# A change to a kernel

A Trainium2 kernel in raw Bass. Each change is traced through the code before it is run; then its result is given, and at the end why.

## The inputs

From the reference program:

~~~python
kernel_name = 'mk_conv_preact_d1_conv_nchw768_r2_e411df'
_drawn_inputs = setup_inputs
def setup_inputs(seed: int=0):
    np.random.seed(seed)
    _w = jnp.asarray
    def _rec_inputs():
        import jax
        import jax.numpy as jnp
        _gk = jax.random.key(seed)
        x = -0.0002221 + 1 * jax.random.normal(jax.random.fold_in(_gk, 1), (32, 384, 32, 32), jnp.float32)
        return x
    x = _rec_inputs()
    def _L0_conv_setup():
        import jax, jax.numpy as jnp
        import numpy as np
        DIM = 384
        HEADS = 12
        B, C, H, W = (32, DIM, 32, 32)
        key = jax.random.key(seed)
        k1, k2, k3, k4 = jax.random.split(key, 4)
        x = jax.random.normal(k1, (B, C, H, W), dtype=jnp.float32)
        scale = 1.0 / np.sqrt(DIM)
        qkv_w = jax.random.normal(k2, (DIM, DIM), dtype=jnp.float32) * scale
        temp = jnp.ones((HEADS, 1), dtype=jnp.float32)
        out_w = jax.random.normal(k3, (DIM, DIM), dtype=jnp.float32) * scale
        out_b = jax.random.normal(k4, (DIM,), dtype=jnp.float32) * 0.01
        return {'x': x, 'qkv_w': qkv_w, 'temp': temp, 'out_w': out_w, 'out_b': out_b}
    _L0_conv_all = _L0_conv_setup()
    _L0_conv_in = {k: v for k, v in _L0_conv_all.items() if k in ('qkv_w', 'temp', 'out_w', 'out_b')}
    del _L0_conv_all
    return {'x': x, 'L0_conv_qkv_w': _L0_conv_in['qkv_w'], 'L0_conv_temp': _L0_conv_in['temp'], 'L0_conv_out_w': _L0_conv_in['out_w'], 'L0_conv_out_b': _L0_conv_in['out_b']}
def setup_inputs(seed=0):
    import zlib
    import numpy as np
    out = dict(_drawn_inputs(seed))
    spreads = {'L0_conv_temp': (1.0, 0.6)}
    factors = {'L0_conv_out_b': 6.263}
    for name, (base, spread) in spreads.items():
        noise = np.random.default_rng([zlib.crc32(name.encode()), seed]).standard_normal(out[name].shape)
        drawn = base * np.exp(spread * noise) if base else spread * noise
        out[name] = jnp.asarray(drawn.astype(out[name].dtype))
    for name, factor in factors.items():
        out[name] = (out[name] * factor).astype(out[name].dtype)
    return out
~~~

## The kernel

This version passes the check below. Parts that the changes do not touch are left out, as marked.

~~~python
from contextlib import ExitStack
import concourse.bass as bass
from concourse import mybir
ALU = mybir.AluOpType
ACT = mybir.ActivationFunctionType
F32 = mybir.dt.float32
F32R = mybir.dt.float32r
AX_X = mybir.AxisListType.X
P = 128
GROUPS = 32
GN_EPS = 1e-5
NORM_FLOOR = 1e-12
SUM_FLOOR = 1e-8
SLOTS = 4
BANK = 512
QUAD = 32
(GN_MEASURED, GN_AGGREGATED, GN_LOGGED, GN_SEEDED, GN_SCALED, GN_RESIDUE, GN_ROOTED, GN_STEPS) = range(1, 9)
# ... lines 18 to 24 stand in the diff
TILE_STEPS = 5
class Image:
    def __init__(self, number, slot):
        self.number, self.slot = number, slot % SLOTS
    def __add__(self, n):
        return Image(self.number + n, self.slot + n)
    def __sub__(self, n):
        return self + -n
    def follows(self, n):
        return not isinstance(self.number, int) or self.number >= n
    def counts(self, each, more=0):
        return self.number * each + more
    def of(self, dram):
        known = isinstance(self.number, int)
        return dram[self.number] if known else dram[bass.ds(self.number, 1)].squeeze(0)
FIRST = Image(0, 0)
def conv_attention(nc, x, qkv_w, temp, out_w, out_b, y):
    B, C, H, W = x.shape
    N = H * W
    HEADS = temp.shape[0]
    D = C // HEADS
    T = C // P
    HPT = P // D
    HALVES = N // BANK
# ... lines 49 to 52 left out
    x_img = x.rearrange("b (p t) h w -> b p (t h w)", t=T)
    y_img = y.rearrange("b (p t) h w -> b p (t h w)", t=T)
    with ExitStack() as ctx:
        def sb(name, shape, dt=F32):
            return ctx.enter_context(nc.sbuf_tensor(name, shape, dt))
        def pb(name, shape):
            return ctx.enter_context(nc.psum_tensor(name, shape, F32))
        def sem(name):
            return ctx.enter_context(nc.semaphore(name))
        X = sb("X", [P, SLOTS, T * N])
        XN = sb("XN", [P, T, N])
        XH = sb("XH", [P, T, N], F32R)
        XL = sb("XL", [P, T, N], F32R)
        WV = sb("WV", [P, 2, T, N])
        WS = sb("WS", [P, 2, T, N])
        UH = sb("UH", [P, T, N], F32R)
        UL = sb("UL", [P, T, N], F32R)
        W1H = sb("W1H", [P, T, C], F32R)
        W1L = sb("W1L", [P, T, C], F32R)
        W2H = sb("W2H", [P, T, C], F32R)
        W2L = sb("W2L", [P, T, C], F32R)
        identity = sb("identity", [P, P])
        head_mask = sb("head_mask", [P, T, QUAD])
        ones = sb("ones", [P, P])
# ... lines 77 to 79 left out
        bias = sb("bias", [P, T])
# ... lines 81 to 95 left out
        sumsq = sb("sumsq", [P, T])
        inv = sb("inv", [P, 2, T])
        headsum = sb("headsum", [P, T, QUAD])
        smax = sb("smax", [P, BLOCKS])
# ... lines 100 to 106 stand in the diff
        pick = sb("pick", [P, T, HEADS])
        pi_tot = sb("pi_tot", [P, T])
        dots = sb("dots", [P, 4, T])
        stats_dram = nc.dram_tensor("stats_rows", [P, T * HALVES * 6], F32).ap()
        pi_dram = nc.dram_tensor("pi", [HEADS, BLOCKS * QUADS * (QUAD + 1)], F32).ap()
        acc = pb("acc", [P, T, N])
        spread_ps = pb("spread_ps", [P, 2, BANK])
        scores = spread_ps[:, 1]
        ST = scores[:, N // QUADS:2 * N // QUADS].rearrange("p (b h) -> p b h", h=QUAD)
        EX = scores[:, 0:BLOCKS * HEADS].rearrange("p (b h) -> p b h", h=HEADS)
# ... lines 117 to 123 stand in the diff
        w2_loaded = sem("w2_loaded")
        consts_loaded = sem("consts_loaded")
        masks_step = sem("masks_step")
        w2_mixed = sem("w2_mixed")
# ... lines 128 to 136 left out
        w2_lo = sem("w2_lo")
        mm_gn = sem("mm_gn")
        xh_read = sem("xh_read")
        gn_step = sem("gn_step")
        stats_written = sem("stats_written")
        stats_gathered = sem("stats_gathered")
        xn_done = sem("xn_done")
        xh_done = sem("xh_done")
        xl_done = sem("xl_done")
        m1_done = sem("m1_done")
        squared = sem("squared")
        w_kept = sem("w_kept")
        headsum_step = sem("headsum_step")
        scores_done = sem("scores_done")
        sm_step = sem("sm_step")
        exp_done = sem("exp_done")
        pi_written = [sem(f"pi_written_{t}") for t in range(T)]
# ... lines 154 to 164 stand in the diff
        y_done = sem("y_done")
        def turned(k):
            if k in (T, T + 1):
                return (scores, small)[k - T][:, 0:C]
            bank = k if k < T else T * HALVES - 1
            return acc[:, bank // HALVES, (bank % HALVES) * BANK:(bank % HALVES) * BANK + C]
# ... lines 171 to 173 left out
        mixed_w2 = WS[:, 1].rearrange("p t n -> p (t n)")[:, 0:T * C]
        def has(j):
            return not isinstance(j.number, int) or 0 <= j.number < B
# ... lines 177 to 187 stand in the diff
            return dots[:, 3, t:t + 1]
        def wait_weighed(eng, j, t):
            if by_tiles(j):
                eng.wait_ge(tile_step, tile_steps(j, t, TILE_STEPS))
            else:
                eng.wait_ge(u_step, j.counts(U_STEPS, ATTENDED + t + 1))
        def in_blocks(tile):
            return tile.rearrange("p (b n) -> p b n", n=QUAD)
        def norm_of(j):
            return norm[:, j.slot % 2, 0:1], norm[:, j.slot % 2, 1:2]
        def w_tile(j, t):
# ... lines 199 to 206 stand in the diff
            return X[:, j.slot, t * N:(t + 1) * N]
        def write_stats(eng, j):
            if has(j):
                eng.wait_ge(gn_step, j.counts(GN_STEPS, GN_MEASURED))
                if j.follows(BY_MATMUL + 1):
                    eng.wait_ge(stats_gathered, j.counts(16, -16 * BY_MATMUL))
                eng.dma_start(stats_dram, stats[:].rearrange("p k s -> p (k s)")).then_inc(stats_written, 16)
        def gather_stats(eng, j):
            if has(j):
                eng.wait_ge(gn_step, j.counts(GN_STEPS, GN_AGGREGATED - GN_STEPS))
# ... lines 217 to 220 left out
        def pipeline(eng, step, first, last):
            loop_first, loop_end = 2, B - 2
            assert (loop_end - loop_first) % SLOTS == 0
            for i in range(first, loop_first):
                step(Image(i, i))
            with eng.Fori(loop_first, loop_end - SLOTS + 1, SLOTS) as i:
                for k in range(SLOTS):
                    step(Image(i + k, loop_first + k))
            for i in range(loop_end, last + 1):
                step(Image(i, i))
        block = ctx.enter_context(nc.Block())
        @block.sync
        def _(sp):
            def load(j):
                if has(j):
# ... lines 236 to 243 stand in the diff
                load(Image(j, j))
            def store(j):
                if has(j):
                    sp.wait_ge(y_done, j.counts(T, T))
                    sp.dma_start(j.of(y_img), X[:, j.slot, :]).then_inc(y_stored, 16)
            def store_part(j, begin, end, finished):
                sp.wait_ge(y_done, j.counts(T, finished))
                columns = slice(begin, end)
                sp.dma_start(j.of(y_img)[:, columns], X[:, j.slot, columns]).then_inc(y_stored, 16)
            def spread_pi(j):
                if has(j):
                    sp.wait_ge(sm_step, j.counts(SM_STEPS, SM_STEPS))
                    tiles = range(1 if by_pe(j) else 0, T)
                    for t in tiles:
                        rows = pi_dram[t * HPT:(t + 1) * HPT].rearrange("h (b q n) -> q (h b) n", b=BLOCKS, q=QUADS)
                        sp.dma_start(rows, PIT[:, t, :]).then_inc(pi_written[t], 16)
# ... lines 260 to 264 left out
            def step(i):
# ... lines 266 to 278 left out
            last = Image(B - 1, B - 1)
# ... lines 280 to 285 left out
        def _(pool):
# ... lines 287 to 301 left out
            def step(i):
# ... lines 303 to 321 left out
        def _(act):
# ... lines 323 to 342 left out
            def u_hi(j, t):
                if has(j):
                    wait_weighed(act, j, t)
                    if j.follows(1):
                        act.wait_ge(m2_done, j.counts(T))
                        act.wait_ge(ul_done[t], j.counts(1))
                    act.activation(UH[:, t, :], w_tile(j, t), ACT.Copy).then_inc(uh_done, 1)
            def square_w(i, t):
                if has(i):
                    act.wait_ge(m1_done, i.counts(T, t + 1))
                    if i.follows(2):
                        act.wait_ge(u_step, i.counts(U_STEPS, t + 1 - 2 * U_STEPS))
                        act.wait_ge(scores_done, i.counts(1, -1))
                    if i.follows(1):
                        act.wait_ge(headsum_step, i.counts(HEADSUM_STEPS))
                    act.activation(square_tile(i, t), acc[:, t, :], ACT.Square,
                                   accum_out=sumsq[:, t:t + 1]).then_inc(squared, 1)
            def keep_w(i, t):
                if has(i):
                    act.wait_ge(m1_done, i.counts(T, t + 1))
                    if not i.follows(2) and i.follows(1):
                        act.wait_ge(w2_lo, T)
                    if i.follows(2):
                        act.wait_ge(uh_done, i.counts(T, t + 1 - 2 * T))
                        act.wait_ge(ul_done[t], i.counts(1, -1))
                    act.activation(w_tile(i, t), acc[:, t, :], ACT.Copy).then_inc(w_kept, 1)
            def normalise(j, t):
                if has(j):
                    rstd_j, shift_j = norm_of(j)
                    act.wait_ge(gn_step, j.counts(GN_STEPS, GN_STEPS))
                    act.wait_ge(xl_done, j.counts(T, t + 1 - T))
                    act.activation(XN[:, t, :], x_tile(j, t), ACT.Identity, bias=shift_j,
                                   scale=rstd_j).then_inc(xn_done, 1)
            def x_hi(j, t):
                if has(j):
                    rstd_j, shift_j = norm_of(j)
                    act.wait_ge(gn_step, j.counts(GN_STEPS, GN_STEPS))
                    if j.follows(1):
                        act.wait_ge(m1_done, j.counts(T))
                        act.wait_ge(xl_done, j.counts(T, t + 1 - T))
                    act.activation(XH[:, t, :], x_tile(j, t), ACT.Identity, bias=shift_j,
                                   scale=rstd_j).then_inc(xh_done, 1)
# ... lines 385 to 388 left out
            def widen_heads(j):
                act.wait_ge(heads_kept, pe_spread(j))
                if j.follows(1):
                    act.wait_ge(u_step, (j - 1).counts(U_STEPS, 1))
                act.activation(wide_heads(j).rearrange("p (b d h) -> p b d h", b=BLOCKS, d=D),
                               pi_heads[:].unsqueeze(2).to_broadcast([P, BLOCKS, D, HPT]), ACT.Copy)\
                    .then_inc(heads_widened, 1)
            def step(i):
# ... lines 397 to 406 left out
                keep_w(i, 2)
                normalise(i + 1, 0)
                x_hi(i + 1, 0)
                exponentials(i)
                normalise(i + 1, 1)
                x_hi(i + 1, 1)
                normalise(i + 1, 2)
# ... lines 414 to 419 stand in the diff
                keep_w(zero, 0)
                group_seeds(one)
# ... lines 422 to 467 stand in the diff
                columns1 = raw_w1.rearrange("p o (c k) -> p k o c", k=T)
                columns2 = mixed_w2.rearrange("p (m o c) -> p o m c", m=T, o=T)
                for k in ks:
                    for m in range(T):
                        raw = columns1[:, k, m, :] if k < T else columns2[:, k - T, m, :]
                        if k < T:
                            into = turned(k)[:, m * P:(m + 1) * P].rearrange("p (d h) -> p h d", h=HPT)
                        else:
                            into = turned(k)[:, m * P:(m + 1) * P]
                        last = pe.transpose(into, raw, identity[:])
                    last.then_inc(weights_turned, 1)
            def idle_turns(into, count):
                for _ in range(count):
                    pe.matmul(into, ones[:], ones[:], start=True, stop=True)
            def group_means(j):
                pe.wait_ge(groups_set, 2)
                pe.wait_ge(mm_gn, j.counts(MM_VARIANCES, MM_AGGREGATED))
                pe.matmul(small[:, 0:1], group_mean[:], part_mv[:, 0:1], start=True, stop=True).then_inc(mm_gn, 1)
            def group_variances(j):
                pe.wait_ge(mm_gn, j.counts(MM_VARIANCES, MM_SPREAD))
                pe.matmul(small[:, 1:2], group_mean[:], spread[:], start=True, stop=True).then_inc(mm_gn, 1)
            def term(out, m, left, right, n, k):
                w, r = left[n == 1], right[n == 2]
                for h in range(HALVES):
                    last = pe.matmul(out[:, h * BANK:(h + 1) * BANK], w[:, k, m * P:(m + 1) * P],
                                     r[:, k, h * BANK:(h + 1) * BANK], start=(n == 0 and k == 0),
                                     stop=(n == 2 and k == T - 1))
                return last
            def product(out, m, left, right, before, inside):
                order = [(n, k) for k in range(T) for n in (0, 1)] + [(2, k) for k in range(T)]
                for n, k in order:
# ... lines 499 to 501 left out
                    last = term(out, m, left, right, n, k)
# ... lines 503 to 505 left out
            def first_product(i, t):
                def before(n, k):
                    if t == 0 and n == 0:
                        pe.wait_ge(xh_done, i.counts(T, k + 1))
                    if t == 0 and n == 2:
                        pe.wait_ge(xl_done, i.counts(T, k + 1))
                if has(i):
                    acc_left(i - 2, t)
                    product(acc[:, t, :], t, (W1H, W1L), (XH, XL), before, {}).then_inc(m1_done, 1)
            def second_product(j, t, inside):
                def before(n, k):
                    if t == 0 and n == 0:
                        pe.wait_ge(uh_done, j.counts(T, k + 1))
                    if t == 0 and n == 2:
                        pe.wait_ge(ul_done[k], j.counts(1, 1))
                pe.wait_ge(squared, (j + 1).counts(T, t + 1))
                pe.wait_ge(w_kept, (j + 1).counts(T, t + 1))
                product(acc[:, t, :], t, (W2H, W2L), (UH, UL), before, inside).then_inc(m2_done, 1)
            def opening_product(i, order, between):
                for t, ns in order:
                    if ns == (0, 1) and i.follows(1):
# ... lines 527 to 532 stand in the diff
                            if t == 0 and n == 2:
                                pe.wait_ge(xl_done, i.counts(T, k + 1))
                            last = term(acc[:, t, :], t, (W1H, W1L), (XH, XL), n, k)
                        if t == T - 1 and ns == (0, 1):
                            last.then_inc(xh_read, 1)
                        elif ns == (2,) and k == T - 1:
                            last.then_inc(m1_done, 1)
                        for other in between.get((t, ns, k), ()):
                            other()
            def product_by_k(j):
# ... lines 543 to 563 stand in the diff
                pe.wait_ge(headsum_step, i.counts(HEADSUM_STEPS, HEADSUM_STEPS))
                pe.wait_ge(squared, i.counts(T, T))
                if i.follows(1):
                    pe.wait_ge(sm_step, i.counts(SM_STEPS))
                for t in range(T):
                    for q in range(QUADS):
                        block_q = square_tile(i, t).rearrange("p (b q r) -> p q b r", q=QUADS, r=QUAD)[:, q]
# ... lines 571 to 580 stand in the diff
                for b in range(BLOCKS):
                    last = pe.transpose(spread_ps[:].rearrange("p k n -> p (k n)")[:, b * P:(b + 1) * P],
                                        wide_heads(j)[:, b * P:(b + 1) * P], identity[:])
# ... lines 584 to 597 stand in the diff
            pe.matmul(temp_ps, ones[0:1, :], temp_row[0:1, :], start=True, stop=True).then_inc(temp_spread, 1)
            idle_turns(acc[:, T - 1, 0:P], IDLE_TURNS[0])
            group_means(FIRST)
# ... lines 601 to 603 left out
            group_variances(FIRST)
            turn_weights(range(1, T))
            idle_turns(acc[:, T - 1, 0:P], IDLE_TURNS[1])
            def turn_w2():
                pe.wait_ge(w2_mixed, 1)
                pe.wait_ge(temp_kept, 1)
                pe.wait_ge(gn_step, GN_AGGREGATED)
                turn_weights(range(T, 2 * T))
            hi, lo = (0, 1), (2,)
            pe.wait_ge(weights_lo, T)
            opening_product(FIRST, [(0, hi), (1, hi), (0, lo), (2, hi), (1, lo), (2, lo)],
# ... lines 615 to 628 stand in the diff
        @block.vector
        def _(dve):
            def at_channels(out, per_head):
                return dve.tensor_tensor(out, head_mask[:, :, 0:HEADS],
                                         per_head.unsqueeze(1).to_broadcast([P, T, HEADS]), ALU.mult)
            dve.memset(ones[:], 1.0).then_inc(ones_set, 1)
# ... lines 635 to 648 left out
            def group_stats(j, tiles):
                if not has(j):
                    return
                if j.follows(1):
                    dve.wait_ge(x_loaded, j.counts(16))
# ... lines 654 to 662 stand in the diff
            def part_moments(j):
                dve.wait_ge(gn_step, j.counts(GN_STEPS, GN_MEASURED))
                dve.bn_aggr(part_mv[:], stats[:].rearrange("p k s -> p (k s)")).then_inc(mm_gn, 1)
            def part_spreads(j):
                dve.wait_ge(mm_gn, j.counts(MM_VARIANCES, MM_MEANS))
                dve.tensor_scalar(offset[:], small[:, 0:1], part_mv[:, 0:1], None, ALU.subtract).then_inc(mm_gn, 1)
                dve.wait_ge(mm_gn, j.counts(MM_VARIANCES, MM_OFFSET))
                dve.tensor_scalar(spread[:], offset[:], offset[:], part_mv[:, 1:2], ALU.mult, ALU.add)\
                    .then_inc(mm_gn, 1)
            def moments_kept(j):
                dve.wait_ge(mm_gn, j.counts(MM_VARIANCES, MM_VARIANCES))
                dve.tensor_copy(group_mv[:], small[:, 0:2]).then_inc(gn_step, 1)
            def group_moments(j):
                if has(j):
                    dve.wait_ge(stats_gathered, j.counts(16, 16 - 16 * BY_MATMUL))
                    dve.memset(wait_cell[:], 0.0)
                    dve.bn_aggr(group_mv[:], gathered[:]).then_inc(gn_step, 1)
            def group_norm(j):
                if has(j):
                    rstd_j, shift_j = norm_of(j)
                    dve.wait_ge(gn_step, j.counts(GN_STEPS, GN_SEEDED))
                    dve.tensor_scalar(scaled[:], group_mv[:, 1:2], GN_EPS, seed[:], ALU.add, ALU.mult).then_inc(gn_step, 1)
                    dve.wait_ge(gn_step, j.counts(GN_STEPS, GN_SCALED))
                    dve.tensor_scalar(residue[:], scaled[:], seed[:], -3.0, ALU.mult, ALU.add).then_inc(gn_step, 1)
                    dve.wait_ge(gn_step, j.counts(GN_STEPS, GN_RESIDUE))
                    if j.follows(2):
                        dve.wait_ge(xn_done, j.counts(T, -T))
                        dve.wait_ge(xh_done, j.counts(T, -T))
                    dve.tensor_scalar(rstd_j, residue[:], -0.5, seed[:], ALU.mult, ALU.mult).then_inc(gn_step, 1)
                    dve.wait_ge(gn_step, j.counts(GN_STEPS, GN_ROOTED))
                    dve.tensor_scalar(shift_j, group_mv[:, 0:1], -1.0, rstd_j, ALU.mult, ALU.mult).then_inc(gn_step, 1)
            def normalise(j, t):
                rstd_j, shift_j = norm_of(j)
                dve.wait_ge(gn_step, j.counts(GN_STEPS, GN_STEPS))
# ... lines 697 to 702 stand in the diff
                dve.wait_ge(xh_read, j.counts(T, t + 1 - T))
                dve.wait_ge(xl_done, j.counts(T, t + 1 - T))
                dve.tensor_scalar(XH[:, t, :], x_tile(j, t), rstd_j, shift_j, ALU.mult, ALU.add).then_inc(xh_done, 1)
            def x_lo(j, t):
                dve.wait_ge(xn_done, j.counts(T, t + 1))
                dve.wait_ge(xh_done, j.counts(T, t + 1))
                dve.tensor_tensor(XL[:, t, :], XN[:, t, :], XH[:, t, :].bitcast(F32), ALU.subtract)\
                    .then_inc(xl_done, 1)
# ... lines 711 to 723 left out
            def softmax_shift(j):
# ... lines 725 to 730 left out
                link(dve.tensor_tensor(SE[:], ST[:, :, 0:HEADS],
                                       smax[:].unsqueeze(2).to_broadcast([P, BLOCKS, HEADS]), ALU.subtract),
                     follows=False)
            def softmax_divide(j):
                if not has(j):
                    return
                link = chain(sm_step, j.counts(SM_STEPS, SM_SHIFTED))
                dve.wait_ge(exp_done, j.counts(1, 1))
                link(dve.tensor_reduce(ssum[:], EX, AX_X, ALU.add))
                link(dve.reciprocal(srec[:], ssum[:]))
# ... lines 741 to 748 stand in the diff
                    for t in range(T):
                        if j.follows(2) or rows_moved(j, t) > 0:
                            dve.wait_ge(pi_written[t], rows_moved(j, t))
                link(dve.transpose(PIT[:, :, 0:QUAD], scores[:, P:P + HEADS * BLOCKS]))
                link(dve.tensor_reduce(PIT[:, :, QUAD], PIT[:, :, 0:QUAD], AX_X, ALU.add), follows=False)
            def dot(j, t):
                if has(j):
# ... lines 756 to 758 left out
                    dve.tensor_tensor_reduce(in_blocks(square_tile(j, t)), PIB[:, t, :, 0:QUAD],
                                             in_blocks(square_tile(j, t)), 1.0, 0.0,
                                             ALU.mult, ALU.add, dots[:, 0, t:t + 1]).then_inc(u_step, 1)
            def attention(j, k):
                total, dot_all, both, inverse = pi_tot[:], dots[:, 0], dots[:, 1], dots[:, 2]
# ... lines 764 to 775 left out
                done.then_inc(u_step, 1)
            def weigh(j, t):
                if has(j):
                    dve.wait_ge(u_step, j.counts(U_STEPS, ATTENDED))
                    dve.wait_ge(w_kept, j.counts(T, t + 1))
                    dve.scalar_tensor_tensor(in_blocks(w_tile(j, t)), in_blocks(w_tile(j, t)), dots[:, 3, t:t + 1],
                                             PIB[:, t, :, 0:QUAD], ALU.mult, ALU.mult).then_inc(u_step, 1)
            def attend_tile(j, t, within=()):
                total, dot_t, both, inverse = pi_tot[:, t:t + 1], dots[:, 0, t:t + 1], dots[:, 1, t:t + 1], dots[:, 2, t:t + 1]
                base = tile_steps(j, t, 0)
                if t == 0 and by_pe(j):
                    rows = spread_ps[:].rearrange("p k (b n) -> p (k b) n", n=QUAD)
                    dve.wait_ge(rows_spread, pe_spread(j))
# ... lines 789 to 796 stand in the diff
                    dot(j, t)
                    dve.tensor_reduce(total, PIB[:, t, :, QUAD], AX_X, ALU.add).then_inc(tile_step, 1)
                for other in within:
                    other()
                dve.wait_ge(tile_step, base + 1)
                dve.wait_ge(u_step, j.counts(U_STEPS, t + 1))
                dve.scalar_tensor_tensor(both, total, SUM_FLOOR, dot_t, ALU.add, ALU.add).then_inc(tile_step, 1)
                dve.wait_ge(tile_step, base + 2)
                dve.reciprocal(inverse, both).then_inc(tile_step, 1)
                dve.wait_ge(tile_step, base + 3)
                dve.scalar_tensor_tensor(scale_of(t), total, SUM_FLOOR, inverse, ALU.add, ALU.mult).then_inc(tile_step, 1)
                dve.wait_ge(tile_step, base + 4)
# ... lines 809 to 828 stand in the diff
                    finish_half(j, 2, h)
            def u_lo(j, t):
                if has(j):
                    dve.wait_ge(uh_done, j.counts(T, t + 1))
                    wait_weighed(dve, j, t)
                    if j.follows(1):
                        dve.wait_ge(m2_done, j.counts(T))
                    dve.tensor_tensor(UL[:, t, :], w_tile(j, t), UH[:, t, :].bitcast(F32),
                                      ALU.subtract).then_inc(ul_done[t], 1)
            def finish(j, t):
                if not has(j):
                    return
                dve.wait_ge(m2_done, j.counts(T, t + 1))
                dve.scalar_tensor_tensor(x_tile(j, t), acc[:, t, :], bias[:, t:t + 1], x_tile(j, t),
                                         ALU.add, ALU.add).then_inc(y_done, 1)
            def step(i):
# ... lines 845 to 859 left out
                group_norm(i + 1)
                u_lo(i - 1, 2)
                group_stats(i + 2, [0])
                softmax_shift(i)
# ... lines 864 to 871 stand in the diff
                              AX_X, ALU.add).then_inc(groups_set, 1)
            dve.wait_ge(groups_set, 1)
            dve.tensor_scalar(group_mean[:].rearrange("p (g k) -> p g k", k=PER_GROUP),
                              spans[:].unsqueeze(2).to_broadcast([P, P // PER_GROUP, PER_GROUP]),
                              1.0 / PER_GROUP, None, ALU.mult).then_inc(groups_set, 1)
            group_stats(FIRST, range(T))
            part_moments(FIRST)
            def head_columns(t):
                dve.tensor_reduce(head_mask[:, t, t * HPT:(t + 1) * HPT],
                                  identity[:].rearrange("p (d h) -> p h d", h=HPT), AX_X, ALU.add).then_inc(heads_set, 1)
# ... lines 882 to 890 left out
            dve.tensor_reduce(temp_o[:], pick[:], AX_X, ALU.add).then_inc(temp_kept, 1)
            group_norm(FIRST)
            weights_lower(range(T))
            for t in range(T):
                normalise(FIRST, t)
            for t in range(T - 1):
                x_lo(FIRST, t)
# ... lines 898 to 934 stand in the diff
    import numpy as _np
    import concourse.bacc as _bacc
    from concourse import mybir as _mybir
# ... lines 938 to 944 left out
    shape = arrays["in_x"].shape
# ... lines 946 to 949 left out
~~~

## The check

Each version is built for the chip and then run in the instruction-level simulator with its race detector on. The run must end, and the outputs must be finite and agree with the reference within bounds. A version can fail by a data race, a semaphore race, a deadlock, NaN or inf, wrong values, a read of memory that it has not written, or a refusal by the build. The simulator fills memory that was never written with NaN and refuses most reads of bytes that still belong to an earlier tile.

## Change 1, to the kernel above

~~~diff
--- before.py
+++ after.py
@@ -18,7 +18,7 @@
 MM_AGGREGATED, MM_MEANS, MM_OFFSET, MM_SPREAD, MM_VARIANCES = range(1, 6)
 BY_MATMUL = 3
 HEADSUM_STEPS = 3
-IDLE_TURNS = (6, 4, 8)
+IDLE_TURNS = (4, 4, 15)
 SM_SHIFTED, SM_STEPS = 3, 8
 ATTENDED = 3 + 4
 U_STEPS = ATTENDED + 3
@@ -100,7 +100,6 @@
         SE = sb("SE", [P, BLOCKS, HEADS])
         ssum = sb("ssum", [P, BLOCKS])
         srec = sb("srec", [P, BLOCKS])
-        pi_part = sb("pi_part", [P, HPT])
         pi_heads = sb("pi_heads", [P, BLOCKS, HPT])
         PIT = sb("PIT", [P, T, QUAD + 1])
         PIB = sb("PIB", [P, T, BLOCKS * QUADS, QUAD + 1])
@@ -117,7 +116,8 @@
         PI = scores[:, P:P + HEADS * BLOCKS].rearrange("p (h b) -> p h b", h=HEADS)
         small = spread_ps[:, 0]
         temp_ps = scores[:, C:C + HEADS]
-        first_loaded = [sem(f"first_loaded_{t}") for t in range(T)]
+        first_loaded = [sem(f"first_loaded_{k}") for k in range(T * HALVES)]
+        first_half = sem("first_half")
         x_loaded = sem("x_loaded")
         y_stored = sem("y_stored")
         w1_loaded = sem("w1_loaded")
@@ -154,11 +154,10 @@
         pi_spread = [sem(f"pi_spread_{t}") for t in range(T)]
         u_step = sem("u_step")
         tile_step = sem("tile_step")
-        tile_held = sem("tile_held")
         heads_kept = sem("heads_kept")
         heads_widened = sem("heads_widened")
         rows_spread = sem("rows_spread")
-        totals_spread = sem("totals_spread")
+        totals_kept = sem("totals_kept")
         uh_done = sem("uh_done")
         ul_done = [sem(f"ul_done_{t}") for t in range(T)]
         m2_done = sem("m2_done")
@@ -177,11 +176,11 @@
         def by_tiles(j):
             return not j.follows(1) or has(j) and not has(j + 1)
         def by_pe(j):
-            return j.follows(1) and by_tiles(j)
+            return not j.follows(1)
         def pe_spread(j):
             return 1
         def rows_moved(j, t, more=0):
-            return j.counts(16, more - (16 if t == 0 and False else 0))
+            return j.counts(16, more - (16 if t == 0 and True else 0))
         def tile_steps(j, t, steps):
             return (T * TILE_STEPS if j.follows(1) else 0) + TILE_STEPS * t + steps
         def scale_of(t):
@@ -199,8 +198,6 @@
             return WV[:, j.slot % 2, t, :]
         def square_tile(j, t):
             return WS[:, j.slot % 2, t, :]
-        def wide_part(j):
-            return square_tile(j + 1, 1)[:, 0:P]
         def wide_heads(j):
             return square_tile(j + 1, 0)
         def x_tile(j, t):
@@ -236,8 +233,9 @@
                     if j.follows(2):
                         sp.wait_ge(x_loaded, j.counts(16, -16))
                     sp.dma_start(X[:, j.slot, :], j.of(x_img)).then_inc(x_loaded, 16)
-            for t in range(T):
-                sp.dma_start(x_tile(FIRST, t), FIRST.of(x_img)[:, t * N:(t + 1) * N]).then_inc(first_loaded[t], 16)
+            for k in range(T * HALVES):
+                columns = slice(k * BANK, (k + 1) * BANK)
+                sp.dma_start(X[:, FIRST.slot, columns], FIRST.of(x_img)[:, columns]).then_inc(first_loaded[k], 16)
             sp.dma_start(raw_w1, qkv_w.rearrange("(t p) c -> p t c", t=T)).then_inc(w1_loaded, 16)
             sp.dma_start(raw_w2, out_w.rearrange("(p t) o -> p (t o)", t=T)).then_inc(w2_loaded, 16)
             for j in range(1, SLOTS):
@@ -414,6 +412,10 @@
                 x_hi(i + 1, 2)
                 write_stats(act, i + 2)
                 gather_stats(act, i + 2)
+            def totals(j):
+                act.wait_ge(rows_spread, 1)
+                act.activation(square_tile(j + 1, 1), spread_ps[:].rearrange("p k n -> p (k n)"), ACT.Copy,
+                               accum_out=pi_tot[:, 0:1]).then_inc(totals_kept, 1)
             def first_steps():
                 zero, one, two = FIRST, FIRST + 1, FIRST + 2
                 square_w(zero, 0)
@@ -422,46 +424,40 @@
                 square_w(zero, 1)
                 square_w(zero, 2)
                 keep_w(zero, 1)
-                normalise(one, 0)
                 keep_w(zero, 2)
+                act.wait_ge(xn_done, one.counts(T, T - 1))
+                normalise(one, T - 1)
                 exponentials(zero)
-                normalise(one, 1)
-                normalise(one, 2)
+                widen_heads(zero)
+                totals(zero)
+                u_hi(zero, 0)
+                act.wait_ge(w_kept, one.counts(T, 1))
                 square_w(one, 0)
+                act.wait_ge(w_kept, one.counts(T, 2))
+                square_w(one, 1)
                 group_seeds(two)
-                keep_w(one, 0)
-                square_w(one, 1)
                 square_w(one, 2)
-                keep_w(one, 1)
-                normalise(two, 0)
-                u_hi(zero, 0)
                 keep_w(one, 2)
-                x_hi(two, 0)
                 u_hi(zero, 1)
                 u_hi(zero, 2)
                 exponentials(one)
-                for t in range(1, T):
+                for t in range(T):
                     normalise(two, t)
                     x_hi(two, t)
+            def x_hi_half():
+                rstd_0, shift_0 = norm_of(FIRST)
+                act.wait_ge(gn_step, GN_STEPS)
+                act.activation(XH[:, 0, 0:BANK], x_tile(FIRST, 0)[:, 0:BANK], ACT.Identity, bias=shift_0,
+                               scale=rstd_0).then_inc(first_half, 1)
+                act.activation(XH[:, 0, BANK:N], x_tile(FIRST, 0)[:, BANK:N], ACT.Identity, bias=shift_0,
+                               scale=rstd_0).then_inc(xh_done, 1)
             w1_higher()
-            for t in range(T):
+            x_hi_half()
+            for t in range(1, T):
                 x_hi(FIRST, t)
             w2_higher()
             first_steps()
-            pipeline(act, step, 2, B - 1)
-            last = Image(B - 1, B - 1)
-            widen_heads(last)
-            act.wait_ge(heads_kept, 2)
-            act.wait_ge(u_step, last.counts(U_STEPS, 2 - U_STEPS))
-            act.activation(wide_part(last).rearrange("p (d h) -> p d h", d=D),
-                           pi_part[:].unsqueeze(1).to_broadcast([P, D, HPT]), ACT.Copy).then_inc(heads_widened, 1)
-            u_hi(last, 0)
-            act.wait_ge(m2_done, last.counts(T))
-            act.wait_ge(xl_done, last.counts(T, T))
-            act.wait_ge(m1_done, last.counts(T, T))
-            act.activation(XN[:, 0, :], acc[:, T - 1, :], ACT.Identity, bias=bias[:, T - 1:T]).then_inc(tile_held, 1)
-            u_hi(last, 1)
-            u_hi(last, 2)
+            pipeline(act, step, 2, B)
         @block.tensor
         def _(pe):
             def turn_weights(ks):
@@ -527,6 +523,15 @@
                         pe.wait_ge(squared, i.counts(T, t + 1 - T))
                         pe.wait_ge(w_kept, i.counts(T, t + 1 - T))
                     for k in range(T):
+                        if not i.follows(1) and (t, ns, k) == (0, (0, 1), 0):
+                            pe.wait_ge(first_half, 1)
+                            for h in range(HALVES):
+                                if h == 1:
+                                    pe.wait_ge(xh_done, 1)
+                                for w in (W1H, W1L):
+                                    pe.matmul(acc[:, 0, h * BANK:(h + 1) * BANK], w[:, 0, 0:P],
+                                              XH[:, 0, h * BANK:(h + 1) * BANK], start=(w is W1H), stop=False)
+                            continue
                         for n in ns:
                             if t == 0 and n == 0:
                                 pe.wait_ge(xh_done, i.counts(T, k + 1))
@@ -543,21 +548,22 @@
                 for k in range(T):
                     pe.wait_ge(uh_done, j.counts(T, k + 1))
                     for t in range(T):
-                        if k == 0 and j.follows(1) and t == T - 1:
-                            pe.wait_ge(tile_held, 1)
-                        elif k == 0 and j.follows(1):
+                        if k == 0 and j.follows(1):
                             acc_left(j - 1, t)
                         elif k == 0:
                             pe.wait_ge(squared, (j + 1).counts(T, t + 1))
                             pe.wait_ge(w_kept, (j + 1).counts(T, t + 1))
                         for n in (0, 1):
                             term(acc[:, t, :], t, (W2H, W2L), (UH, UL), n, k)
-                for t in range(T):
-                    for k in range(T):
-                        if t == 0:
-                            pe.wait_ge(ul_done[k], j.counts(1, 1))
-                        last = term(acc[:, t, :], t, (W2H, W2L), (UH, UL), 2, k)
-                    last.then_inc(m2_done, 1)
+                    if k == 0 and not j.follows(1):
+                        head_sums(j + 1)
+                lower = [(t, k) for t in range(T) for k in range(T)]
+                for t, k in lower if j.follows(1) else sorted(lower, key=lambda tk: tk[1]):
+                    if t == 0:
+                        pe.wait_ge(ul_done[k], j.counts(1, 1))
+                    last = term(acc[:, t, :], t, (W2H, W2L), (UH, UL), 2, k)
+                    if k == T - 1:
+                        last.then_inc(m2_done, 1)
             def head_sums(i):
                 if not has(i):
                     return
@@ -571,10 +577,6 @@
                         last = pe.matmul(scores[q * QUAD:(q + 1) * QUAD, 0:N // QUADS], headsum[:, t, :],
                                          block_q, start=(t == 0), stop=(t == T - 1))
                 last.then_inc(scores_done, 1)
-            def spread_totals(j):
-                pe.wait_ge(heads_widened, 2)
-                pe.wait_ge(y_done, (j - 1).counts(T, 1))
-                pe.matmul(acc[:, 0, 0:1], wide_part(j), ones[:, 0:1], start=True, stop=True).then_inc(totals_spread, 1)
             def spread_heads(j):
                 pe.wait_ge(heads_widened, pe_spread(j))
                 pe.wait_ge(sm_step, j.counts(SM_STEPS, SM_STEPS))
@@ -584,14 +586,14 @@
                 last.then_inc(rows_spread, 1)
             def step(i):
                 if not has(i):
+                    idle_turns(small[:, P:2 * P], IDLE_TURNS[2])
                     product_by_k(i - 1)
                     return
-                late = not has(i + 1)
                 first_product(i, 0)
                 first_product(i, 1)
                 first_product(i, 2)
                 second_product(i - 1, 0, {(2, 0): lambda: head_sums(i)})
-                second_product(i - 1, 1, {(1, 2): lambda: spread_heads(i), (2, 1): lambda: spread_totals(i)} if late else {})
+                second_product(i - 1, 1, {})
                 second_product(i - 1, 2, {})
             pe.wait_ge(consts_loaded, 32)
             pe.wait_ge(ones_set, 1)
@@ -615,14 +617,13 @@
                             {(0, hi, 2): [turn_w2],
                              (0, lo, 2): [lambda: pe.wait_ge(w2_copied, T)],
                              (2, hi, 0): [lambda: group_means(FIRST + 1)],
-                             (2, hi, 2): [lambda: group_variances(FIRST + 1)]})
+                             (2, hi, 1): [lambda: group_variances(FIRST + 1)]})
             opening_product(FIRST + 1, [(0, hi), (1, hi), (2, hi), (0, lo), (1, lo), (2, lo)],
                             {(0, hi, 1): [lambda: head_sums(FIRST)],
-                             (0, lo, 1): [lambda: group_means(FIRST + 2)],
-                             (1, lo, 0): [lambda: group_variances(FIRST + 2)]})
-            pe.wait_ge(gn_step, (FIRST + 2).counts(GN_STEPS, GN_AGGREGATED))
-            idle_turns(small[:, P:2 * P], IDLE_TURNS[2])
-            head_sums(FIRST + 1)
+                             (1, hi, 2): [lambda: spread_heads(FIRST)],
+                             (1, lo, 0): [lambda: pe.wait_ge(tile_step, tile_steps(FIRST, 0, TILE_STEPS)),
+                                          lambda: group_means(FIRST + 2)],
+                             (2, lo, 1): [lambda: group_variances(FIRST + 2)]})
             pe.wait_ge(w2_lo, T)
             product_by_k(FIRST)
             pipeline(pe, step, 2, B)
@@ -654,9 +655,9 @@
                 if j.follows(BY_MATMUL + 1) and tiles[0] == 0:
                     dve.wait_ge(stats_written, j.counts(16, -16 * BY_MATMUL))
                 for t in tiles:
-                    if not j.follows(1):
-                        dve.wait_ge(first_loaded[t], 16)
                     for h in range(HALVES):
+                        if not j.follows(1):
+                            dve.wait_ge(first_loaded[t * HALVES + h], 16)
                         last = dve.bn_stats(stats[:, t * HALVES + h, :], x_tile(j, t)[:, h * BANK:(h + 1) * BANK])
                     if t == T - 1:
                         last.then_inc(gn_step, 1)
@@ -697,6 +698,10 @@
                 if j.follows(1):
                     dve.wait_ge(xl_done, j.counts(T, t + 1 - T))
                 dve.tensor_scalar(XN[:, t, :], x_tile(j, t), rstd_j, shift_j, ALU.mult, ALU.add).then_inc(xn_done, 1)
+            def keep_w(i, t):
+                dve.wait_ge(m1_done, i.counts(T, t + 1))
+                dve.wait_ge(w2_lo, T)
+                dve.tensor_copy(w_tile(i, t), acc[:, t, :]).then_inc(w_kept, 1)
             def x_hi(j, t):
                 rstd_j, shift_j = norm_of(j)
                 dve.wait_ge(gn_step, j.counts(GN_STEPS, GN_STEPS))
@@ -741,8 +746,6 @@
                 if by_pe(j):
                     dve.tensor_tensor(pi_heads[:], EX[:, :, 0:HPT],
                                       srec[:].unsqueeze(2).to_broadcast([P, BLOCKS, HPT]), ALU.mult).then_inc(heads_kept, 1)
-                    dve.wait_ge(heads_kept, 1)
-                    dve.tensor_reduce(pi_part[:], pi_heads[:].rearrange("p b h -> p h b"), AX_X, ALU.add).then_inc(heads_kept, 1)
                 link(dve.tensor_tensor(PI.rearrange("p h b -> p b h"), EX,
                                        srec[:].unsqueeze(2).to_broadcast([P, BLOCKS, HEADS]), ALU.mult))
                 if j.follows(1):
@@ -789,8 +792,7 @@
                     dve.wait_ge(squared, j.counts(T, t + 1))
                     dve.tensor_tensor_reduce(in_blocks(square_tile(j, t)), rows, in_blocks(square_tile(j, t)), 1.0, 0.0,
                                              ALU.mult, ALU.add, dot_t).then_inc(u_step, 1)
-                    total = acc[:, 0, 0:1]
-                    dve.wait_ge(totals_spread, 1)
+                    dve.wait_ge(totals_kept, 1)
                     dve.memset(wait_cell[:], 0.0).then_inc(tile_step, 1)
                 else:
                     rows = PIB[:, t, :, 0:QUAD]
@@ -809,20 +811,17 @@
                 dve.wait_ge(w_kept, j.counts(T, t + 1))
                 dve.scalar_tensor_tensor(in_blocks(w_tile(j, t)), in_blocks(w_tile(j, t)), scale_of(t), rows,
                                          ALU.mult, ALU.mult).then_inc(tile_step, 1)
-            def finish_held(j):
-                dve.wait_ge(tile_held, 1)
-                dve.tensor_tensor(x_tile(j, T - 1), XN[:, 0, :], x_tile(j, T - 1), ALU.add).then_inc(y_done, 1)
             def finish_half(j, t, h):
                 columns = slice(h * BANK, (h + 1) * BANK)
                 dve.wait_ge(m2_done, j.counts(T, t + 1))
                 dve.scalar_tensor_tensor(x_tile(j, t)[:, columns], acc[:, t, columns], bias[:, t:t + 1],
                                          x_tile(j, t)[:, columns], ALU.add, ALU.add).then_inc(y_done, 1)
             def last_step(j):
-                for t in range(1, T):
+                finish(j - 1, 2)
+                for t in range(T):
                     attend_tile(j, t)
                 for t in range(T):
                     u_lo(j, t)
-                finish_held(j - 1)
                 finish(j, 0)
                 finish(j, 1)
                 for h in range(HALVES):
@@ -864,8 +863,6 @@
                 softmax_divide(i)
                 group_stats(i + 2, range(1, T))
                 finish(i - 1, 0)
-                if not has(i + 1):
-                    attend_tile(i, 0)
                 finish(i - 1, 1)
             dve.wait_ge(masks_step, 3)
             dve.tensor_reduce(spans[:], identity[:].rearrange("p (g k) -> p g k", k=PER_GROUP),
@@ -898,37 +895,40 @@
             one, two, three = FIRST + 1, FIRST + 2, FIRST + BY_MATMUL
             group_stats(one, range(T))
             part_moments(one)
+            dve.wait_ge(mm_gn, one.counts(MM_VARIANCES, MM_AGGREGATED))
+            group_stats(two, [0])
+            part_spreads(one)
             dve.wait_ge(temp_kept, 2)
             dve.tensor_tensor(head_temp[:], head_mask[:], temp_o[:].unsqueeze(2).to_broadcast([P, T, QUAD]),
                               ALU.mult).then_inc(temp_kept, 1)
-            part_spreads(one)
             moments_kept(one)
             group_norm(one)
             for t in range(T):
                 x_hi(one, t)
             head_sum_weights(FIRST)
+            normalise(one, 0)
+            normalise(one, 1)
             softmax_shift(FIRST)
             softmax_divide(FIRST)
-            group_stats(two, range(T))
+            group_stats(two, [1, 2])
             part_moments(two)
+            attend_tile(FIRST, 0)
+            keep_w(one, 0)
             dve.wait_ge(mm_gn, two.counts(MM_VARIANCES, MM_AGGREGATED))
-            group_stats(three, [0])
             part_spreads(two)
-            moments_kept(two)
-            group_stats(three, [1])
-            group_norm(two)
-            attend_tile(FIRST, 0)
+            keep_w(one, 1)
+            attend_tile(FIRST, 1, [lambda: moments_kept(two)])
             head_sum_weights(one)
-            attend_tile(FIRST, 1)
             attend_tile(FIRST, 2)
             dve.memset(wait_cell[:], 0.0).then_inc(u_step, U_STEPS - T)
             softmax_shift(one)
+            group_norm(two)
             softmax_divide(one)
             for t in range(T):
                 u_lo(FIRST, t)
             finish(FIRST, 0)
             finish(FIRST, 1)
-            group_stats(three, [2])
+            group_stats(three, range(T))
             pipeline(dve, step, 2, B)
 _INS = ["x", "L0_conv_qkv_w", "L0_conv_temp", "L0_conv_out_w", "L0_conv_out_b"]
 def kernel(**inputs):
~~~

### Trace

1. Hunks in order:
- IDLE_TURNS is retuned. `pi_part` goes.
- `first_loaded` becomes six semaphores, and `first_half` is new.
- `tile_held` and `totals_spread` go; `totals_kept` comes.
- `by_pe` moves from the last image to image 0. `rows_moved` for tile 0 drops by 16. `wide_part` goes.
- SP loads image 0 by half tiles.
- ACT gets `totals`, a new `first_steps` order, `x_hi_half`, and a pipeline to B without the tail.
- PE gets a split first term, `head_sums` inside `product_by_k`, k-major low terms for image 0, `spread_heads(FIRST)` at (1,hi,2), and moved group matmuls.
- DVE gets per-half waits, its own `keep_w`, totals from `pi_tot`, a new `last_step` and a new opening order.

2. Half loads. With T=3 and HALVES=2, k = 2t+h covers columns t·1024+h·512. `first_loaded[t * HALVES + h]` matches the slice that bn_stats reads. Closed.

3. Split XH. ACT writes columns 0:512 (`first_half`), then 512:1024 (`xh_done`=1). PE waits for `first_half`, then for `xh_done` before h=1. W1H has start=True on each 512-column bank, then W1L accumulates. `continue` skips only a between entry (0,hi,0), and none exists. DVE `x_lo(FIRST,0)` waits for xh_done 1, the second half. The first half is earlier on ACT, whose queue is strict FIFO in the Trainium skill's TensorE page, but issue order alone is not a completion claim. Of the bn_stats of an image only the last carries an increment, so this leaves a small doubt and no fault shown.

4. Counts shared by two engines. `w_kept`: ACT makes 1..3. DVE `keep_w(one,0)` needs m1_done 4, and PE reaches that only after w_kept≥3 at (2,hi), so it makes 4, then 5. ACT waits for 4 and 5, then makes 6. `xn_done`: DVE makes 3, then 4 and 5; ACT waits for `one.counts(T, T - 1)`=5, then makes 6. `xh_done`: DVE's 4..6 wait for `xh_read` 1..3. All three are ordered.

5. Could the opening deadlock? DVE `part_spreads(one)` needs group_means at (2,hi,0), `moments_kept(one)` needs variances at (2,hi,1), and `x_hi(one)` follows. PE then stops at head_sums(FIRST), which `head_sum_weights(FIRST)` feeds. `softmax_shift` and the divide need ACT exponentials, after normalise(one,2), after DVE's two normalises, which come earlier. PE at (1,hi,2) needs heads_widened and sm_step 8. PE at (1,lo,0) needs tile_step 5 from attend_tile(FIRST,0), which needs rows_spread 1 and totals_kept 1. Each producer lies earlier on its queue.

6. Later part: DVE `keep_w(one,0)` needs m1_done 4, issued at (0,lo,2), before the (1,lo,0) wait. `part_spreads(two)` gets means from (1,lo,0). `keep_w(one,1)` gets m1_done 5 before (2,lo). `moments_kept(two)` needs mm_gn 15 from (2,lo,1). ACT `group_seeds(two)` follows, then square_w and keep_w of tile 2. PE `product_by_k` k=0 gets w_kept 6, then head_sums(one), which feeds `softmax_shift(one)`. No cycle in the printed lines.

7. Stats and moments. `group_stats(two,[0])` overwrites stats after mm_gn≥6, which marks bn_aggr(one) complete. image two's MEASURED is 17, after group_norm(one) made 16. image three is 25, after group_norm(two) made 24.

8. WS[:,1,0] holds wide_heads, and PE's reads end at rows_spread. ACT has waited for that in `totals` before `square_w(one,0)`. WS[:,1,1] is the scratch of totals. `u_hi(zero,0)` waits for tile_step 5, which follows totals_kept, before `square_w(one,1)`.

9. PSUM rows: `spread_ps` is two banks. spread_heads fills all 1024 columns after sm_step 8, so PI and EX are consumed. The next PE writes to either bank, group_means(two) and head_sums(one), come after tile_step 5, behind both readers. Writes against reads are closed.

10. The readers against each other. ACT: `act.wait_ge(rows_spread, 1)`, then an activation over all of `spread_ps`, banks 0 and 1, 128 partitions. DVE in attend_tile(FIRST,0): `dve.wait_ge(rows_spread, pe_spread(j))`, the `squared` wait (1, met long before), then tensor_tensor_reduce over `rows`, the same banks. Only afterwards does `dve.wait_ge(totals_kept, 1)` stand. Both streams cover 1024 elements and open on one increment. DVE may arrive later, after `group_stats(two, [1, 2])` and part_moments, but ACT may be held too by `widen_heads`, which PE must consume first. Nothing orders the two in either direction.

11. Is a read against a read a conflict? The Trainium skill's PSUM page says ScalarE and VectorE reads of one bank and quadrant at the same time raise PSUM_COLLISION and return wrong data. The change itself orders such a pair elsewhere: `act.wait_ge(w_kept, one.counts(T, 1))` before `square_w(one, 0)`, where both engines read acc tile 0. Step 10 has no such wait before the first DVE read. This is an unordered bank conflict.

12. Tile 0 DMA route. For image 1, pi_written[0] needs 0, so no wait, and SP now moves t=0, giving 16; image 2 needs 16. The last image uses PIB for t=0 with SP range(0,T). The gather lines are left out.

13. Last image. tile_step base is 15+5t. `finish(j - 1, 2)` runs first, so `acc_left(30,2)` can be met. ACT step(32): printed functions test `has`; exponentials is left out. Idle turns write small columns 128..255, which nothing reads afterwards.

14. k-major low terms: m2_done increments come at k=2 for t=0,1,2, with the stop flag there and ul_done[k] waited at t=0. Correct. pi_tot[:,0:1] receives the sum over 1024 columns, and totals_kept precedes its use.

15. Weighing: order, counts and values close, apart from the small doubt of step 3. What remains is ACT `totals` against DVE's first dot on spread_ps, released by the same semaphore with no edge between them. The forecast is a PSUM bank conflict, uncertain in so far as the checker may flag only pairs with a write.

Verdict before the run: it fails with a data race (chance of passing: 46 in 100).

### Result

The version failed with a data race.

~~~text
PsumBankConflict: PSUM bank conflict (core 0): DVE READ(spread_ps) and the earlier Activation READ(spread_ps) both use PSUM bank 6, partitions 0-31, and nothing orders them: the earlier instruction is Activation instruction #29 and engine DVE is only synchronized with Activation instructions through #28.
Prior Instruction I-513 : ACT Activation wait:S[rows_spread]>=1 out=[dt.float32@WS_set+4096:[[6144, 128], [1, 1024]], dt.float32@pi_tot_set:[[3, 128], [1, 1]]] in=[dt.float32@spread_ps_set:[[1024, 128], [1, 1024]], 0, 1, 0] func=ActivationFunctionType.Copy  update:S[totals_kept]++1
Current Instruction I-2643 : DVE TENSOR_TENSOR_REDUCE wait:S[squared]>=1 out=[dt.float32@WS_set:[[6144, 128], [1, 1024]], dt.float32@dots_set:[[12, 128], [1, 1]]] in=[dt.float32@spread_ps_set:[[1024, 128], [1, 1024]], dt.float32@WS_set:[[6144, 128], [1, 1024]], 0, 1] isa_opcode=174 verify=True op_name=TENSOR_TENSOR_REDUCE rd1_en=True subdim=0 shape=CustomDveShape.TTSS imm2=0.0 row=1 perf_max=0 stateful=False 
~~~

## Trying a fix

Steps 10 and 11 found it: Activation I-513 is `totals`, updating `totals_kept`, and DVE I-2643 is the tile 0 dot. Both read `spread_ps`, reported at bank 6, partitions 0-31. The `totals_kept` wait must precede the dot; delaying ACT instead would need another edge.

~~~diff
--- before.py
+++ after.py
@@ -790,8 +790,8 @@
                     rows = spread_ps[:].rearrange("p k (b n) -> p (k b) n", n=QUAD)
                     dve.wait_ge(rows_spread, pe_spread(j))
+                    dve.wait_ge(totals_kept, 1)
                     dve.wait_ge(squared, j.counts(T, t + 1))
                     dve.tensor_tensor_reduce(in_blocks(square_tile(j, t)), rows, in_blocks(square_tile(j, t)), 1.0, 0.0,
                                              ALU.mult, ALU.add, dot_t).then_inc(u_step, 1)
-                    dve.wait_ge(totals_kept, 1)
                     dve.memset(wait_cell[:], 0.0).then_inc(tile_step, 1)
                 else:
~~~

`totals_kept` now completes the ACT read before the DVE dot and the later weighing read of both banks. It also still precedes the use of `pi_tot`. ACT needs only `heads_kept`, `rows_spread` and earlier work, none of which depends on this dot, so no wait cycle appears. No count changes. The remaining risk is a later fault hidden by this one, chiefly in the omitted PI transfer and last-image lines; the printed order favours a pass. Chance of passing: 82 in 100.

The patched version passed the check.

The patched version passed, so the run confirms that ordering the ACT read before the DVE read is enough for the check; it was not run on a chip. The patch cures the fault and adds only that order. It gives up no part of the change, only the overlap of the two reads, which was the fault. The reverse order, with `totals` waiting for `u_step` >= 1, would be another place to mend.

## Why change 1 failed

The deciding rule comes from the message, and the Trainium skill's PSUM page states it too: two engines in one bank and quadrant collide even when both only read. A shared wait on the producer, `rows_spread`, does not order its two readers.

Before the change only DVE read `spread_ps` in this branch. The totals came from a PE matmul into `acc[:, 0, 0:1]`.

By the same page a chip would be harmed when the reads overlap: `PSUM_COLLISION`, status 1004, and mostly wrong data for colliding readers. That is not run.

The trace in hindsight. The trace's forecast was right, and for the real cause. Steps 10 and 11 decided it, and they hold.

The result settles the doubt left in step 15: the checker does flag a read against a read. The patched version, which moves only the `totals_kept` wait, also ran without a report on the small doubt of step 3 about the half tile of XH. That settles it for the simulator only.

Step 5 is wrong in one detail that did not matter to the result. It says that `softmax_shift` needs ACT `exponentials`, but only `softmax_divide` waits for `exp_done`; the shift comes before it on the DVE and writes `SE`. Its other orders still stand.

Steps 12 and 13 left the gather lines and `exponentials` open, as lines left out.

To carry over. When a change gives a second engine a read in a PSUM bank and quadrant that another engine also reads, at the same address or another, check that a wait or a chain of waits orders the two reads themselves. A wait placed after the second read, or a shared wait on the producer, does not.
